# Start-up rework of a GRU and mixture FFN kernel: constant fills, small loads and the mixing table move between engines and queues

A Trainium2 kernel in raw Bass, reviewed for correctness before it was run.

## The reference

~~~python
import numpy as np
import jax
import jax.numpy as jnp
def _softmax(x, axis=-1):
    return jax.nn.softmax(x, axis=axis)
def _gelu(x):
    return jax.nn.gelu(x, approximate=True)
def _silu(x):
    return jax.nn.silu(x)
def _sigmoid(x):
    return jax.nn.sigmoid(x)
def _layernorm(x, axis=-1, eps=1e-05):
    m = jnp.mean(x, axis=axis, keepdims=True)
    v = jnp.var(x, axis=axis, keepdims=True)
    return (x - m) / jnp.sqrt(v + eps)
def _scatter_add(tgt, idx, src, axis=0):
    return tgt.at[idx].add(src)
def _segment_sum(src, seg, n):
    return jax.ops.segment_sum(src, seg, n)
kernel_name = 'mk_adaln_ffn_d1_seqx_r8_ed85ca'
def setup_inputs(seed: int=0):
    np.random.seed(seed)
    _w = jnp.asarray
    def _rec_inputs():
        import jax
        import jax.numpy as jnp
        _rk = jax.random.key(seed)
        x = -1.394e-06 + 0.9999 * jax.random.normal(jax.random.fold_in(_rk, 1), (32, 32, 256), jnp.float32)
        _lenS = 32 - jax.random.randint(jax.random.fold_in(_rk, 7), (32,), 0, max(1, 32 // 4) + 1, jnp.int32)
        _lenS2 = 32 - jax.random.randint(jax.random.fold_in(_rk, 8), (32,), 0, max(1, 32 // 4) + 1, jnp.int32)
        cond_2048 = -0.00499425 + 1.0058 * jax.random.normal(jax.random.fold_in(_rk, 11), (32, 256), jnp.float32)
        return (x, cond_2048)
    x, cond_2048 = _rec_inputs()
    def _L0_cond_setup():
        import jax, jax.numpy as jnp
        import numpy as np
        B, T, D = (16, 128, 256)
        key = jax.random.key(seed)
        k0, k1, k2, k3 = jax.random.split(key, 4)
        scale = 1.0 / np.sqrt(D)
        return {'initial_state': jax.random.normal(k0, (B, D), jnp.float32), 'inputs': jax.random.normal(k1, (B, T, D), jnp.float32), 'W_ih': jax.random.normal(k2, (D, 3 * D), jnp.float32) * scale, 'W_hh': jax.random.normal(k3, (D, 3 * D), jnp.float32) * scale, 'b_ih': jnp.zeros((3 * D,), jnp.float32), 'b_hh': jnp.zeros((3 * D,), jnp.float32)}
    _L0_cond_all = _L0_cond_setup()
    _L0_cond_in = {k: v for k, v in _L0_cond_all.items() if k in ('W_ih', 'W_hh', 'b_ih', 'b_hh')}
    del _L0_cond_all
    def _L0_ffn_setup():
        import jax, jax.numpy as jnp
        import numpy as np
        H = 256
        I = 128
        K = 8
        E = 128
        TOPK = 4
        EPS = 1e-08
        key = jax.random.key(seed)
        ks = jax.random.split(key, 10)
        s = 0.02
        return {'x': jax.random.normal(ks[0], (4, 256, H), jnp.float32), 'w_router': jax.random.normal(ks[1], (H, E), jnp.float32) * s, 'w_gate': jax.random.normal(ks[2], (H, K * I), jnp.float32) * s, 'w_up': jax.random.normal(ks[3], (H, K * I), jnp.float32) * s, 'w_down': jax.random.normal(ks[4], (I, H), jnp.float32) * s, 'amplitudes': jax.random.normal(ks[5], (E, K, 2), jnp.float32) * 0.1, 'expert_scale': jnp.ones((E,), jnp.float32), 'shared_w_gate': jax.random.normal(ks[6], (H, 2 * I), jnp.float32) * s, 'shared_w_up': jax.random.normal(ks[7], (H, 2 * I), jnp.float32) * s, 'shared_w_down': jax.random.normal(ks[8], (2 * I, H), jnp.float32) * s}
    _L0_ffn_all = _L0_ffn_setup()
    _L0_ffn_in = {k: v for k, v in _L0_ffn_all.items() if k in ('w_router', 'w_gate', 'w_up', 'w_down', 'amplitudes', 'expert_scale', 'shared_w_gate', 'shared_w_up', 'shared_w_down')}
    del _L0_ffn_all
    return {'x': x, 'cond_2048': cond_2048, 'L0_cond_W_ih': _L0_cond_in['W_ih'], 'L0_cond_W_hh': _L0_cond_in['W_hh'], 'L0_cond_b_ih': _L0_cond_in['b_ih'], 'L0_cond_b_hh': _L0_cond_in['b_hh'], 'L0_ffn_w_router': _L0_ffn_in['w_router'], 'L0_ffn_w_gate': _L0_ffn_in['w_gate'], 'L0_ffn_w_up': _L0_ffn_in['w_up'], 'L0_ffn_w_down': _L0_ffn_in['w_down'], 'L0_ffn_amplitudes': _L0_ffn_in['amplitudes'], 'L0_ffn_expert_scale': _L0_ffn_in['expert_scale'], 'L0_ffn_shared_w_gate': _L0_ffn_in['shared_w_gate'], 'L0_ffn_shared_w_up': _L0_ffn_in['shared_w_up'], 'L0_ffn_shared_w_down': _L0_ffn_in['shared_w_down']}
def reference(x, cond_2048, L0_cond_W_ih, L0_cond_W_hh, L0_cond_b_ih, L0_cond_b_hh, L0_ffn_w_router, L0_ffn_w_gate, L0_ffn_w_up, L0_ffn_w_down, L0_ffn_amplitudes, L0_ffn_expert_scale, L0_ffn_shared_w_gate, L0_ffn_shared_w_up, L0_ffn_shared_w_down):
    import jax
    import jax.numpy as jnp
    def _L0_cond_ref(initial_state, inputs, W_ih, W_hh, b_ih, b_hh):
        import jax, jax.numpy as jnp
        import numpy as np
        B, T, D = (16, 128, 256)
        def cell(h, x):
            gi = x @ W_ih + b_ih
            gh = h @ W_hh + b_hh
            i_r, i_z, i_n = jnp.split(gi, 3, axis=-1)
            h_r, h_z, h_n = jnp.split(gh, 3, axis=-1)
            r = jax.nn.sigmoid(i_r + h_r)
            z = jax.nn.sigmoid(i_z + h_z)
            n = jnp.tanh(i_n + r * h_n)
            h_new = (1.0 - z) * n + z * h
            return (h_new, h_new)
        xs = jnp.swapaxes(inputs, 0, 1)
        _, hs = jax.lax.scan(cell, initial_state, xs)
        return jnp.swapaxes(hs, 0, 1)
    def _L0_ffn_ref(x, w_router, w_gate, w_up, w_down, amplitudes, expert_scale, shared_w_gate, shared_w_up, shared_w_down):
        import jax, jax.numpy as jnp
        import numpy as np
        H = 256
        I = 128
        K = 8
        E = 128
        TOPK = 4
        EPS = 1e-08
        B, S, _ = x.shape
        T = B * S
        xt = x.reshape(T, H)
        probs = jax.nn.softmax(xt @ w_router, axis=-1)
        topk_p, topk_idx = jax.lax.top_k(probs, TOPK)
        topk_w = topk_p / (jnp.sum(topk_p, axis=-1, keepdims=True) + EPS)
        gate = (xt @ w_gate).reshape(T, K, I)
        up = (xt @ w_up).reshape(T, K, I)
        basis = jax.nn.silu(gate) * up
        p = amplitudes[..., 0] ** 2 + amplitudes[..., 1] ** 2
        mix = p / (jnp.sum(p, axis=-1, keepdims=True) + EPS)
        mix_sel = mix[topk_idx]
        mixed = jnp.einsum('tek,tki->tei', mix_sel, basis)
        down = jnp.einsum('tei,ih->teh', mixed, w_down)
        coeff = topk_w * expert_scale[topk_idx]
        out = jnp.einsum('teh,te->th', down, coeff)
        shared = jax.nn.silu(xt @ shared_w_gate) * (xt @ shared_w_up) @ shared_w_down
        out = out + shared
        return out.reshape(B, S, H)
    x = x + _L0_ffn_ref(_L0_cond_ref(cond_2048, x, L0_cond_W_ih, L0_cond_W_hh, L0_cond_b_ih, L0_cond_b_hh), L0_ffn_w_router, L0_ffn_w_gate, L0_ffn_w_up, L0_ffn_w_down, L0_ffn_amplitudes, L0_ffn_expert_scale, L0_ffn_shared_w_gate, L0_ffn_shared_w_up, L0_ffn_shared_w_down)
    return x
_drawn_inputs = setup_inputs
def setup_inputs(seed=0):
    import zlib
    import numpy as np
    out = dict(_drawn_inputs(seed))
    spreads = {'L0_cond_b_ih': (0.0, 0.8), 'L0_cond_b_hh': (0.0, 0.8), 'L0_ffn_expert_scale': (1.0, 0.6)}
    factors = {'cond_2048': 8.0,
     'L0_cond_W_ih': 8.0,
     'L0_cond_W_hh': 8.0,
     'L0_ffn_w_router': 8.0,
     'L0_ffn_w_gate': 8.0,
     'L0_ffn_w_up': 8.0,
     'L0_ffn_w_down': 8.0,
     'L0_ffn_amplitudes': 8.0,
     'L0_ffn_shared_w_gate': 8.0,
     'L0_ffn_shared_w_up': 8.0,
     'L0_ffn_shared_w_down': 8.0}
    for name, (base, spread) in spreads.items():
        noise = np.random.default_rng([zlib.crc32(name.encode()), seed]).standard_normal(out[name].shape)
        drawn = base * np.exp(spread * noise) if base else spread * noise
        out[name] = jnp.asarray(drawn.astype(out[name].dtype))
    for name, factor in factors.items():
        out[name] = (out[name] * factor).astype(out[name].dtype)
    return out
~~~

## The kernel before

This version passed the check below.

Parts that the change does not touch are left out, as marked.

~~~python
from contextlib import ExitStack
import concourse.bass as bass
from concourse import mybir
F32 = mybir.dt.float32
F32R = mybir.dt.float32r
BF16 = mybir.dt.bfloat16
ALU = mybir.AluOpType
ACT = mybir.ActivationFunctionType
B, T, D = 32, 32, 256
P = 128
Q = 32
NJ = P // Q
FJ = D // NJ
KB = D // P
TC = P // B
NC = T // TC
E, K, I = 128, 8, 128
TOPK, EPS = 4, 1e-8
UW = 256
NU = K * I // UW + 1
RING = 2
NB = 3
LOWEST, HIGHEST = -3.0e38, 3.0e38
FIRST = 2
HN, R, Z, IN = 0, FJ, 2 * FJ, 3 * FJ
HALF = 3 * FJ
GI = 2 * HALF + FJ
WARM = 40
def build(nc, x, cond, w_ih, w_hh, b_ih, b_hh, w_router, w_gate, w_up, w_down, amplitudes, expert_scale,
          sw_gate, sw_up, sw_down, out):
    with ExitStack() as ctx:
        def sb(name, shape, dt=F32):
            return ctx.enter_context(nc.sbuf_tensor(name, shape, dt))
        def bank(name):
            return ctx.enter_context(nc.psum_tensor(name, [P, 512], F32))
        def sem(name):
            return ctx.enter_context(nc.semaphore(name))
# ... lines 38 to 46 left out
        dlo_w = sb("dlo_w", [P, 3, D], F32R)
        bi4 = sb("bi4", [NJ, 3, FJ])
        bh4 = sb("bh4", [NJ, 3, FJ])
        bsum = sb("bsum", [NJ, 3, 4 * FJ])
        bpart = sb("bpart", [NJ, 3, 4 * FJ], BF16)
        bias3 = sb("bias3", [P, 4 * FJ], BF16)
        empty = sb("empty", [P, 2 * P], BF16)
        pick4 = sb("pick4", [NJ, NJ, Q])
        pick = sb("pick", [P, NJ, Q], BF16)
        pick_tok = sb("pick_tok", [P, NJ, P], BF16)
        ident = sb("ident", [P, P])
        ident_r = sb("ident_r", [P, P], F32R)
        wih_hi = sb("wih_hi", [P, KB, 3 * D], F32R)
        wih_lo = sb("wih_lo", [P, KB, 3 * D], F32R)
        amp = sb("amp", [P, K, 2])
        amp2 = sb("amp2", [P, K, 2])
        pk = sb("pk", [P, K])
        psum_k = sb("psum_k", [P, 1])
        prec = sb("prec", [P, 1])
        scale_e = sb("scale_e", [P, 1])
        mix = sb("mix", [P, K])
        xj = sb("xj", [P, T, FJ])
# ... lines 69 to 83 left out
        pre = sb("pre", [P, FJ])
        sc_mul = sb("sc_mul", [P, FJ, 2])
        sc_add = sb("sc_add", [P, FJ, 2])
        sc_out = sb("sc_out", [P, FJ, 2])
# ... lines 88 to 90 left out
        shared = sb("shared", [P, 2, 2 * I])
        lx = sb("lx", [P, E + TOPK])
        v8 = sb("v8", [P, 8])
        keys = sb("keys", [P, 8])
        negmax = sb("negmax", [P, 1])
        ex = sb("ex", [P, E])
        exsum = sb("exsum", [P, 1])
        marked = sb("marked", [P, E + TOPK])
        em = sb("em", [P, E])
        sum4 = sb("sum4", [P, 1])
        den = sb("den", [P, 1])
        rec = sb("rec", [P, 1])
        emT = sb("emT", [P, P])
        coef = sb("coef", [P, 2, K])
        qc = sb("qc", [P, K * I])
        half = sb("half", [P, 4 * I])
        quarter = sb("quarter", [P, 2 * I])
        mixed = sb("mixed", [P, I])
        dhi = sb("dhi", [P, 2, 3, P], F32R)
        dlo = sb("dlo", [P, 2, 3, P], F32R)
        ot = sb("ot", [P, 2, D])
        gates = [bank("gates0"), bank("gates1")]
        unit_bank = [bank(f"unit{n}") for n in range(NB)]
        route = bank("route")
        turned = bank("turned")
        down = bank("down")
        gi_bank = [turned, down]
        LOGITS, EMT, COEF = slice(0, 2 * E), slice(2 * E, 3 * E), slice(3 * E, 3 * E + K)
        last_turned, last_down = gates[1], gates[0]
        ld_bias = sem("ld_bias")
        ld_wih = [sem(f"ld_wih{s}") for s in range(KB)]
        ld_whh = [sem(f"ld_whh{s}") for s in range(KB)]
        ld_h0 = sem("ld_h0")
        ld_x0 = sem("ld_x0")
        ld_x1 = sem("ld_x1")
        ld_x2 = sem("ld_x2")
        ld_xtok = sem("ld_xtok")
        ld_mix = sem("ld_mix")
        ld_routed = sem("ld_routed")
        ld_shared = sem("ld_shared")
        ld_router = sem("ld_router")
        ld_down = sem("ld_down")
        const_ready = sem("const_ready")
        ident_ready = sem("ident_ready")
        wih_split = sem("wih_split")
        xhi_ready = sem("xhi_ready")
        xlo_ready = sem("xlo_ready")
        gi_psum = sem("gi_psum")
        bias_tok_psum = sem("bias_tok_psum")
        bias_tok_ready = sem("bias_tok_ready")
        gi_biased = sem("gi_biased")
        gi_hi = sem("gi_hi")
        gi_lo = sem("gi_lo")
        gi_loaded = [sem(f"gi_loaded{n}") for n in range(RING)]
        omz_ready = sem("omz_ready")
        empty_ready = sem("empty_ready")
        lx_ready = sem("lx_ready")
        tail_mix = sem("tail_mix")
        bias_step = sem("bias_step")
        mix_step = sem("mix_step")
        x_turned = sem("x_turned")
        w_hi = sem("w_hi")
        w_lo = sem("w_lo")
        w_lo_late = sem("w_lo_late")
        gates_ready = sem("gates_ready")
        rz_ready = sem("rz_ready")
        m_ready = sem("m_ready")
        pre_ready = sem("pre_ready")
        n_ready = sem("n_ready")
        blend_ready = sem("blend_ready")
        h_ready = sem("h_ready")
        hT_ready = sem("hT_ready")
        hhalf_ready = sem("hhalf_ready")
        hThi_ready = sem("hThi_ready")
# ... lines 165 to 183 left out
        TOPK_STEPS = 7
        SPLITS = NU + 2
        EARLY_UNITS = 2
        LAST = NC - 1
# ... lines 188 to 193 left out
        def gi_index(n, a):
            return 2 * (n - FIRST) + a
        def gi_due(c, k):
            return [(n, a) for n in range(FIRST, NC) for a in range(2) if gi_slot(n, a) == (c, k)]
        def x_due(c, k):
            early = {FIRST: (0, 0), FIRST + 1: (0, 2)}
            return [n for n in range(FIRST, NC) if early.get(n, (n - 3, 3)) == (c, k)]
        def after(c, k):
            return (c, k - 1) if k else (c - 1, TC - 1)
        def unit_order(p):
            return list(range(NU)) if p < NC - 1 else [NU - 1] + list(range(NU - 1))
        def load_x(queue, t0, t1, loaded):
            for j in range(NJ):
                queue.dma_start(xj[Q * j:Q * (j + 1), t0:t1, :], x[:, t0:t1, FJ * j:FJ * (j + 1)]).then_inc(loaded, 16)
        @block.sync
        def _(sp):
            load_x(sp, 0, TC, ld_x0)
            for s in range(KB):
                sp.dma_start(wih[:, s, :], rows(w_ih, s)).then_inc(ld_wih[s], 16)
            for s in range(KB):
                sp.dma_start(whh[:, s, 0:D], rows(w_hh, s)[:, :, 2 * D:3 * D]).then_inc(ld_whh[s], 16)
                sp.dma_start(whh[:, s, D:3 * D], rows(w_hh, s)[:, :, 0:2 * D]).then_inc(ld_whh[s], 16)
            load_x(sp, TC, 4 * TC, ld_x1)
            for s in range(KB):
                sp.dma_start(rraw[:, s, :], rows(w_router, s)).then_inc(ld_router, 16)
            for g, up, loaded, c0, c1 in ((w_gate, w_up, ld_routed, 0, K * I),
                                          (sw_gate, sw_up, ld_shared, K * I, K * I + 2 * I)):
                for s in range(KB):
                    sp.dma_start(wraw[:, s, 0, c0:c1], rows(g, s)).then_inc(loaded, 16)
                    sp.dma_start(wraw[:, s, 1, c0:c1], rows(up, s)).then_inc(loaded, 16)
            load_x(sp, 4 * TC, T, ld_x2)
            sp.dma_start(draw[:, 0, :], w_down).then_inc(ld_down, 16)
            sp.dma_start(draw[:, 1:3, :], sw_down.rearrange("(s p) n -> p s n", p=P)).then_inc(ld_down, 16)
            for t in range(TC):
                sp.dma_start(xtok[Q * t:Q * (t + 1), :, :],
                             x.rearrange("b (c t) d -> t b c d", t=TC)[t]).then_inc(ld_xtok, 16)
            def relayout(n):
                sp.wait_ge(gi_lo, gi_index(n, 1) + 1)
                if n == FIRST:
                    sp.wait_ge(bias_tok_ready, 6)
                if n >= FIRST + RING:
                    sp.wait_ge(pre_ready, TC * (n - RING + 1))
                for j in range(NJ):
                    sp.dma_start(gi[Q * j:Q * (j + 1), n % RING].bitcast(F32), gi_halves[:, n % 2, j].bitcast(F32))\
                        .then_inc(gi_loaded[n % RING], 16)
            def store(p):
                sp.wait_ge(out_ready, p + 1)
                sp.dma_start(out.rearrange("b (c t) d -> c t b d", t=TC)[p], ot[:, p % 2, :]).then_inc(stored[p % 2], 16)
            relayout(FIRST)
            relayout(FIRST + 1)
            for p in range(NC):
                if FIRST + 2 + p < NC:
                    relayout(FIRST + 2 + p)
                store(p)
            for parity in range(2):
                sp.wait_ge(stored[parity], 16 * (NC // 2))
        @block.gpsimd
        def _(pool):
            for name, dst in ((b_ih, bi4), (b_hh, bh4)):
                pool.dma_start(dst[:, :, :], name.rearrange("(g j c) -> j g c", g=3, j=NJ)).then_inc(ld_bias, 16)
            pool.dma_start(h0[:, :], cond.rearrange("b (j c) -> j b c", j=NJ)).then_inc(ld_h0, 16)
            pool.memset(pick4[:, :, :], 0.0).then_inc(const_ready, 1)
            pool.wait_ge(const_ready, 1)
            pool.affine_select(out=pick4[:, :, :], in_=pick4[:, :, :], compare_op=ALU.not_equal, fill=1.0,
                               base=0, pattern=[[-1, NJ], [0, Q]], channel_multiplier=1).then_inc(const_ready, 1)
            pool.memset(pick[:, :, :], 0.0).then_inc(const_ready, 1)
            pool.dma_start(amp[:, :, :], amplitudes).then_inc(ld_mix, 16)
            pool.dma_start(scale_e[:, :], expert_scale.rearrange("(e o) -> e o", o=1)).then_inc(ld_mix, 16)
            pool.memset(bias3[:, :], 0.0).then_inc(const_ready, 1)
            pool.memset(ident[:, :], 0.0).then_inc(const_ready, 1)
            pool.memset(sc_mul[:, :, :], 0.0).then_inc(const_ready, 1)
            pool.memset(lx[:, E:E + TOPK], LOWEST).then_inc(const_ready, 1)
            pool.memset(keys[:, TOPK:8], LOWEST).then_inc(const_ready, 1)
            pool.memset(pick_tok[:, :, :], 0.0).then_inc(const_ready, 1)
            pool.wait_ge(const_ready, 9)
            for a in range(3):
                for which, width in ((pick, Q), (pick_tok, P)):
                    pool.affine_select(out=which[:, :, :], in_=which[:, :, :], compare_op=ALU.not_equal, fill=1.0,
                                       base=-Q * a, pattern=[[-1, NJ], [0, width]], channel_multiplier=1)\
                        .then_inc(const_ready, 1)
                pool.wait_ge(const_ready, 11 + 2 * a)
            pool.affine_select(out=ident[:, :], in_=ident[:, :], compare_op=ALU.not_equal, fill=1.0,
                               base=0, pattern=[[-1, P]], channel_multiplier=1).then_inc(const_ready, 1)
            def halves(t):
                c, k = t // TC, t % TC
                pool.wait_ge(hT_ready, t + 2)
                if k == 0 and c >= 2:
                    pool.wait_ge(unit_ready, NU * (c - 1))
                pool.tensor_copy(hThi[:, c % 2, :, k, :], hT[:, c % 2, :, k, :]).then_inc(hThi_ready, 1)
                pool.wait_ge(hThi_ready, t + 1)
                pool.tensor_tensor(hTlo[:, c % 2, :, k, :], hT[:, c % 2, :, k, :],
                                   hThi[:, c % 2, :, k, :].bitcast(F32), ALU.subtract).then_inc(hTlo_ready, 1)
            def mix_basis(p):
                pool.wait_ge(coef_ready, p + 1)
                pool.wait_ge(q_ready, NU * p + NU - 1)
                pool.tensor_tensor(qc[:, :].rearrange("p (k i) -> p k i", k=K),
                                   q[:, p % 2, :].rearrange("p (k i) -> p k i", k=K),
                                   coef[:, p % 2, :].rearrange("p (k o) -> p k o", o=1).to_broadcast([P, K, I]),
                                   ALU.mult).then_inc(pool_mix, 1)
                pool.wait_ge(pool_mix, 4 * p + 1)
                pool.tensor_tensor(half[:, :], qc[:, 0:4 * I], qc[:, 4 * I:8 * I], ALU.add).then_inc(pool_mix, 1)
                pool.wait_ge(pool_mix, 4 * p + 2)
                pool.tensor_tensor(quarter[:, :], half[:, 0:2 * I], half[:, 2 * I:4 * I], ALU.add)\
                    .then_inc(pool_mix, 1)
                pool.wait_ge(pool_mix, 4 * p + 3)
                if p >= 1:
                    pool.wait_ge(turned_ready, p)
                pool.tensor_tensor(mixed[:, :], quarter[:, 0:I], quarter[:, I:2 * I], ALU.add)\
                    .then_inc(pool_mix, 1)
            def lo_unit(u):
                pool.wait_ge(w_hi, u + 2)
                cols = slice(UW * u, UW * (u + 1))
# ... lines 306 to 330 left out
            pool.tensor_tensor(wih_lo[:, 1, :], wih[:, 1, :], wih_hi[:, 1, :].bitcast(F32), ALU.subtract)\
                .then_inc(wih_split, 1)
            for c in range(NC):
                for k in range(TC):
                    halves(TC * c + k)
                    if (c, k) == (0, 1):
                        lo_bias()
                    for n, a in gi_due(*after(c, k)):
                        lo_gi(n, a)
                    for n in x_due(c, k):
                        lo_x(n)
                    if c == 1:
                        if k == 0:
                            lo_unit(2)
                            lo_unit(3)
                        if k == 1:
                            lo_unit(4)
                        if k == 3:
                            lo_down()
                    if k == 0 and c >= 2:
                        mix_basis(c - 2)
            mix_basis(LAST - 1)
            scaled = q[:, LAST % 2, :]
            pool.wait_ge(q_ready, NU * LAST + 3)
            pool.tensor_tensor(half[:, 0:2 * I], scaled[:, 0:2 * I], scaled[:, 2 * I:4 * I], ALU.add)\
                .then_inc(tail_mix, 1)
            pool.wait_ge(tail_mix, 1)
            pool.wait_ge(q_ready, NU * LAST + 4)
            pool.tensor_tensor(quarter[:, :], half[:, 0:2 * I], scaled[:, 4 * I:6 * I], ALU.add).then_inc(tail_mix, 1)
        @block.scalar
        def _(act):
            act.wait_ge(const_ready, 16)
            act.activation(ident_r[:, :], ident[:, :], ACT.Copy).then_inc(ident_ready, 1)
            for s in range(KB):
                act.wait_ge(ld_wih[s], 16)
            act.activation(wih_hi[:, :, :], wih[:, :, :], ACT.Copy).then_inc(wih_split, 1)
            def hi_x(n):
                act.wait_ge(x_turned, n)
                if n >= FIRST + 2:
                    act.wait_ge(gi_psum, gi_index(n - 2, 1) + 1)
                act.activation(x_hi[:, n % 2].rearrange("p s b t -> p t s b"),
                               xT[:, TC * n:TC * (n + 1), :].rearrange("p t (s b) -> p t s b", s=KB),
                               ACT.Copy).then_inc(xhi_ready, 1)
            def hi_gi(n, a):
                act.wait_ge(gi_biased, gi_index(n, a) + 1)
                part = gi_halves[:, n % 2, 2 * a:2 * a + 2]
                act.activation(part[:, :, R:IN], part[:, :, HALF + R:HALF + IN].bitcast(F32), ACT.Copy)\
                    .then_inc(gi_hi, 1)
            def copy_bias_tok():
                act.wait_ge(bias_tok_psum, 1)
                for a in range(2):
                    act.activation(bias_tok[:, 2 * a:2 * a + 2, :], gi_bank[a][:, :].rearrange("p (j n) -> p j n", j=2),
                                   ACT.Copy).then_inc(bias_tok_ready, 1)
                act.wait_ge(bias_tok_ready, 2)
                for n in range(2):
                    act.activation(gi_halves[:, n, :, HN:HN + FJ], bias_tok[:, :, HN:HN + FJ], ACT.Copy)\
                        .then_inc(bias_tok_ready, 1)
            def tanh_rz(t):
                act.wait_ge(gates_ready, t + 1)
                act.activation(trz[:, :], gates[t % 2][:, R:R + 2 * FJ], ACT.Tanh, scale=0.5).then_inc(rz_ready, 1)
                act.wait_ge(rz_ready, t + 1)
                act.activation(sc_mul[:, :, 1], trz[:, FJ:2 * FJ], ACT.Copy, bias=0.5, scale=-0.5)\
                    .then_inc(omz_ready, 1)
            def tanh_n(t):
# ... lines 395 to 412 left out
            def softmax_exp(p):
                act.wait_ge(topk_step, TOPK_STEPS * p + 3)
                act.activation(ex[:, :], lx[:, 0:E], ACT.Exp, bias=negmax[:, :], accum_out=exsum[:, :])\
                    .then_inc(ex_ready, 1)
            def copy_emT(p):
# ... lines 418 to 479 left out
        def _(pe):
            def x_part(t):
# ... lines 482 to 484 left out
                for j in range(NJ):
                    which, bias = (pick4[:, j, :], bsum[:, 0, :]) if t == 0 else \
                        (pick[0:2 * Q + NJ, j, :], bias3[0:2 * Q + NJ, :])
                    pe.matmul(g[Q * j:Q * (j + 1), 0:4 * FJ], which, bias,
                              start=True, stop=False, skip_group_check=True)
# ... lines 490 to 496 left out
            def gi_part(n, a):
                dst = gi_bank[a]
                i = gi_index(n, a)
                if i >= 2:
# ... lines 501 to 509 left out
                for s in range(KB):
                    for m, (st, w) in enumerate(((x_hi, wih_hi), (x_hi, wih_lo), (x_lo, wih_hi))):
                        last = pe.matmul(dst[:, :].rearrange("p (j n) -> p j n", j=2)[:, :, R:4 * FJ],
                                         st[:, n % 2, s, :, :].rearrange("p b t -> p (b t)"),
                                         w[:, s, :].rearrange("p (g j c) -> p j g c", g=3, j=NJ)[:, 2 * a:2 * a + 2],
                                         start=(s == 0 and m == 0), stop=(s == KB - 1 and m == 2))
                last.then_inc(gi_psum, 1)
            def bias_for_tokens():
                pe.wait_ge(bias_step, 11)
                for j in range(NJ):
                    last = pe.matmul(gi_bank[j // 2][:, 4 * FJ * (j % 2):4 * FJ * (j % 2 + 1)],
                                     pick_tok[0:2 * Q + NJ, j, :], bias3[0:2 * Q + NJ, :], start=True, stop=True)
                last.then_inc(bias_tok_psum, 1)
            def inject(t):
# ... lines 524 to 529 left out
            def h_part(t):
# ... lines 531 to 540 left out
                last.then_inc(gates_ready, 1)
            def three(dst, p, cols, blocks):
                for s in blocks:
                    for n, (st, w) in enumerate(((hThi, whi), (hThi, wlo), (hTlo, whi))):
                        last = pe.matmul(dst, st[:, p % 2, s, :, :].rearrange("p t b -> p (t b)"), w[:, s, :, cols],
                                         start=(s == 0 and n == 0), stop=(s == KB - 1 and n == 2))
                return last
# ... lines 548 to 574 left out
            def turn_em(p):
                pe.wait_ge(topk_step, TOPK_STEPS * p + 5)
                pe.transpose(route[:, EMT], em[:, :], ident[:, :]).then_inc(emT_turned, 1)
            def coefficients(p):
                if p == 0:
# ... lines 580 to 582 left out
            def turn_hidden(p):
# ... lines 584 to 588 left out
                if p >= 1:
                    pe.wait_ge(dlo_ready, p)
                pe.transpose(turned[:, 0:P], mixed[:, :], ident[:, :])
                pe.transpose(turned[:, P:2 * P], shared[:, p % 2, 0:P], ident[:, :])
                pe.transpose(turned[:, 2 * P:3 * P], shared[:, p % 2, P:2 * P], ident[:, :]).then_inc(turned_ready, 1)
            def project(p):
                n = p + 4
# ... lines 596 to 607 left out
            def last_shared_turned():
                pe.wait_ge(q_ready, NU * LAST + 1)
                for a in range(1, 3):
                    last = pe.transpose(last_turned[:, P * a:P * (a + 1)], shared[:, LAST % 2, P * (a - 1):P * a],
                                        ident[:, :])
                last.then_inc(turned_ready, 1)
            def last_shared_projected():
# ... lines 615 to 619 left out
            def last_mixed():
                pe.wait_ge(tail_mix, 2)
                for n, part in enumerate((quarter[:, 0:I], quarter[:, I:2 * I], q[:, LAST % 2, 6 * I:7 * I],
                                          q[:, LAST % 2, 7 * I:8 * I])):
                    if n == 2:
                        pe.wait_ge(q_ready, NU * NC)
                    last = pe.matmul(last_turned[:, 0:P], part, ident[:, :], start=(n == 0), stop=(n == 3))
                last.then_inc(turned_ready, 1)
                pe.wait_ge(dhi_ready, LAST + 2)
                for n, (st, w) in enumerate(((dhi, dhi_w), (dhi, dlo_w), (dlo, dhi_w))):
                    if n == 2:
                        pe.wait_ge(dlo_ready, LAST + 2)
                    last = pe.matmul(last_down[:, 0:D], st[:, LAST % 2, 0, :], w[:, 0, :],
                                     start=False, stop=(n == 2), skip_group_check=True)
                last.then_inc(down_ready, 1)
            def filler(c, k):
                p = c - 1
                if p >= 0:
                    if k == 0:
                        logits(p)
                        unit(NU * p, range(KB))
                    if k == 1:
                        unit(NU * p + 1, range(KB))
                        unit(NU * p + 2, [0])
                    if k == 2:
                        turn_em(p)
                        unit(NU * p + 2, [1])
                        if p >= 1:
                            turn_hidden(p - 1)
                        unit(NU * p + 3, range(KB))
                        coefficients(p)
                    if k == 3:
                        if p >= 1:
                            project(p - 1)
                        unit(NU * p + 4, range(KB))
                if (c, k) == (0, 0):
                    bias_for_tokens()
                for n, a in gi_due(c, k):
                    gi_part(n, a)
            pe.wait_ge(empty_ready, 1)
            for _ in range(WARM):
                pe.matmul(route[:, 0:2 * P], empty[:, 0:P], empty[:, :], start=True, stop=True)
            pe.wait_ge(const_ready, 2)
            pe.wait_ge(bias_step, 3)
            pe.wait_ge(x_turned, 1)
            x_part(0)
            pe.wait_ge(ident_ready, 1)
            pe.wait_ge(bias_step, 11)
            for c in range(NC):
                for k in range(TC):
                    t = TC * c + k
                    h_part(t)
                    if t + 1 < TC * FIRST:
                        x_part(t + 1)
                    elif t + 1 < T:
                        inject(t + 1)
                    filler(c, k)
            n = NU * LAST
            logits(LAST)
            unit(n, range(KB))
            unit(n + 1, [0])
            turn_em(LAST)
            unit(n + 1, [1])
            unit(n + 2, [0])
            coefficients(LAST)
            last_shared_turned()
            unit(n + 2, [1])
            unit(n + 3, range(KB))
            last_shared_projected()
            turn_hidden(LAST - 1)
            unit(n + 4, range(KB))
            project(LAST - 1)
            last_mixed()
        @block.vector
        def _(dve):
            dve.memset(empty[:, :], 0.0).then_inc(empty_ready, 1)
            dve.wait_ge(ld_bias, 32)
            dve.tensor_copy(bsum[:, 0, HN:HN + FJ], bh4[:, 2, :]).then_inc(bias_step, 1)
            dve.tensor_tensor(bsum[:, 0, R:R + 2 * FJ].rearrange("j (g c) -> j g c", g=2), bi4[:, 0:2, :], bh4[:, 0:2, :],
                              ALU.add).then_inc(bias_step, 1)
            dve.tensor_copy(bsum[:, 0, IN:IN + FJ], bi4[:, 2, :]).then_inc(bias_step, 1)
            dve.wait_ge(bias_step, 3)
            dve.wait_ge(const_ready, 9)
            dve.wait_ge(ld_x0, 16 * NJ)
            dve.transpose(xT[:, 0:TC, :].rearrange("p t f -> p (t f)"),
                          xj[:, 0:TC, :].rearrange("p t f -> p (t f)")).then_inc(x_turned, 1)
            dve.wait_ge(ld_h0, 16)
            dve.transpose(hT0[:, :], h0[:, :]).then_inc(hT_ready, 1)
            dve.tensor_scalar(hhalf[:, :], h0[:, :], 0.5, None, ALU.mult).then_inc(hhalf_ready, 1)
            for a in range(3):
                dve.tensor_copy(bpart[:, a, :], bsum[:, a, :]).then_inc(bias_step, 1)
                dve.wait_ge(bias_step, 4 + 3 * a)
                dve.tensor_copy(bias3[Q * a:Q * a + NJ, :], bpart[:, a, :]).then_inc(bias_step, 1)
                if a < 2:
                    dve.tensor_tensor(bsum[:, a + 1, :], bsum[:, a, :], bpart[:, a, :], ALU.subtract)\
                        .then_inc(bias_step, 1)
                    dve.wait_ge(bias_step, 6 + 3 * a)
            dve.wait_ge(wih_split, 1)
            dve.tensor_tensor(wih_lo[:, 0, :], wih[:, 0, :], wih_hi[:, 0, :].bitcast(F32), ALU.subtract)\
                .then_inc(wih_split, 1)
            def gru_step(t):
                c, k = t // TC, t % TC
                g = gates[t % 2]
                dve.wait_ge(rz_ready, t + 1)
                dve.scalar_tensor_tensor(out=m[:, :], in0=trz[:, 0:FJ], scalar=1.0, in1=g[:, HN:HN + FJ],
                                         op0=ALU.add, op1=ALU.mult).then_inc(m_ready, 1)
                dve.wait_ge(m_ready, t + 1)
                share = g[:, IN:IN + FJ] if c < FIRST else gi[:, c % RING, k, 2 * HALF:GI].bitcast(F32)
                dve.scalar_tensor_tensor(out=pre[:, :], in0=m[:, :], scalar=0.5, in1=share,
                                         op0=ALU.mult, op1=ALU.add).then_inc(pre_ready, 1)
                dve.wait_ge(hhalf_ready, t + 1)
                dve.scalar_tensor_tensor(out=sc_add[:, :, 1], in0=trz[:, FJ:2 * FJ], scalar=1.0, in1=hhalf[:, :],
                                         op0=ALU.add, op1=ALU.mult).then_inc(blend_ready, 1)
                dve.wait_ge(blend_ready, t + 1)
                dve.wait_ge(n_ready, t + 1)
                dve.tensor_tensor_scan(sc_out[:, :, :].rearrange("p f a -> p (f a)"),
                                       sc_mul[:, :, :].rearrange("p f a -> p (f a)"),
                                       sc_add[:, :, :].rearrange("p f a -> p (f a)"),
                                       0.0, ALU.mult, ALU.add).then_inc(h_ready, 1)
# ... lines 739 to 751 left out
            def lo_unit(u):
                dve.wait_ge(w_hi, u + 2)
                cols = slice(UW * u, UW * (u + 1))
                dve.tensor_tensor(wlo[:, :, :, cols], wraw[:, :, :, cols], whi[:, :, :, cols].bitcast(F32),
                                  ALU.subtract).then_inc(w_lo, 1)
            def mixing_table():
                dve.wait_ge(ld_mix, 32)
                dve.tensor_tensor(amp2[:, :, :], amp[:, :, :], amp[:, :, :], ALU.mult).then_inc(mix_step, 1)
                dve.wait_ge(mix_step, 1)
                dve.tensor_tensor(pk[:, :], amp2[:, :, 0], amp2[:, :, 1], ALU.add).then_inc(mix_step, 1)
# ... lines 762 to 767 left out
                dve.wait_ge(mix_step, 5)
                dve.tensor_scalar(mix[:, :], pk[:, :], prec[:, :], scale_e[:, :], ALU.mult, ALU.mult)\
                    .then_inc(mix_step, 1)
            def gated_p1(n):
# ... lines 772 to 777 left out
            def gated_q(n):
# ... lines 779 to 781 left out
                if n % NU == 0 and p >= 2:
                    dve.wait_ge(pool_mix, 4 * (p - 2) + 1)
                dst = q[:, p % 2, UW * u:UW * (u + 1)] if u < NU - 1 else shared[:, p % 2, :]
                dve.scalar_tensor_tensor(out=dst, in0=p1[:, n % 2, :], scalar=0.5, in1=unit_bank[n % NB][:, UW:2 * UW],
                                         op0=ALU.mult, op1=ALU.mult).then_inc(q_ready, 1)
            def scaled_q(u):
# ... lines 788 to 807 left out
            def copy_logits(p):
                dve.wait_ge(logits_ready, p + 1)
                dve.tensor_reduce(lx[:, 0:E], route[:, LOGITS].rearrange("p (a e) -> p e a", a=2), mybir.AxisListType.X,
                                  ALU.add).then_inc(lx_ready, 1)
            def topk_max(p):
                dve.wait_ge(lx_ready, p + 1)
                dve.max(v8[:, :], lx[:, 0:E]).then_inc(topk_step, 1)
            def topk_keys(p):
                dve.wait_ge(topk_step, TOPK_STEPS * p + 1)
                dve.tensor_scalar(negmax[:, :], v8[:, 0:1], -1.0, None, ALU.mult).then_inc(topk_step, 1)
                dve.tensor_copy(keys[:, 0:TOPK], v8[:, 0:TOPK]).then_inc(topk_step, 1)
            def topk_mark(p):
                dve.wait_ge(topk_step, TOPK_STEPS * p + 3)
                dve.match_replace(out=marked[:, :], in_to_replace=keys[:, :], in_values=lx[:, :],
                                  imm_value=HIGHEST).then_inc(topk_step, 1)
            def topk_em(p):
# ... lines 824 to 829 left out
                dve.scalar_tensor_tensor(out=den[:, :], in0=exsum[:, :], scalar=EPS, in1=sum4[:, :],
                                         op0=ALU.mult, op1=ALU.add).then_inc(topk_step, 1)
            def topk_rec(p):
                dve.wait_ge(topk_step, TOPK_STEPS * p + 6)
                dve.reciprocal(rec[:, :], den[:, :]).then_inc(topk_step, 1)
            def scale_coefficients(p):
                dve.wait_ge(topk_step, TOPK_STEPS * (p + 1))
                dve.wait_ge(coef_psum, p + 1)
                dve.tensor_scalar(coef[:, p % 2, :], route[:, COEF], rec[:, :], 0.5 if p == LAST else 1.0,
                                  ALU.mult, ALU.mult).then_inc(coef_ready, 1)
            def lo_turned(p, source, parts, step):
                dve.wait_ge(dhi_ready, step)
                dve.tensor_tensor(dlo[:, p % 2, parts, :], source[:, 0:3 * P].rearrange("p (a b) -> p a b", a=3)[:, parts],
                                  dhi[:, p % 2, parts, :].bitcast(F32), ALU.subtract).then_inc(dlo_ready, 1)
            def residual(p, source):
                dve.wait_ge(down_ready, p + 1)
                if p == 0:
                    dve.wait_ge(ld_xtok, 16 * TC)
                if p >= 2:
                    dve.wait_ge(stored[p % 2], 16 * (p // 2))
                dve.tensor_tensor(ot[:, p % 2, :], source[:, 0:D], xtok[:, p, :], ALU.add).then_inc(out_ready, 1)
            def slot(c, k):
                p = c - 1
                for n, a in gi_due(*after(c, k)):
                    bias_gi(n, a)
                if c == 0:
                    if k == 0:
                        turn_x(TC, 3 * TC, ld_x1)
                    if k == 1:
                        turn_x(3 * TC, 4 * TC, ld_x1)
                        lo_router()
                        mixing_table()
                    if k == 2:
                        lo_unit(0)
                    if k == 3:
                        lo_unit(1)
                elif k == 0:
                    copy_logits(p)
                    topk_max(p)
                    if p >= 1:
                        gated_p1(NU * p - 1)
                    topk_keys(p)
                    if p >= 1:
                        gated_q(NU * p - 1)
                    topk_mark(p)
                elif k == 1:
                    topk_em(p)
                    gated_p1(NU * p)
                    topk_den(p)
                    gated_q(NU * p)
                    topk_rec(p)
                elif k == 2:
                    gated_p1(NU * p + 1)
                    if p >= 1:
                        lo_turned(p - 1, turned, slice(0, 3), p)
                    gated_q(NU * p + 1)
                    scale_coefficients(p)
                elif k == 3:
                    gated_p1(NU * p + 2)
                    gated_p1(NU * p + 3)
                    gated_q(NU * p + 2)
                    gated_q(NU * p + 3)
                    if p >= 1:
                        residual(p - 1, down)
                for n in x_due(c, k):
                    if n >= FIRST + 2:
                        turn_x(TC * n, TC * (n + 1), ld_x2)
            for c in range(NC):
                for k in range(TC):
                    gru_step(TC * c + k)
                    slot(c, k)
            n = NU * LAST
            gated_p1(n - 1)
            copy_logits(LAST)
            gated_q(n - 1)
            topk_max(LAST)
            topk_keys(LAST)
            topk_mark(LAST)
            topk_em(LAST)
# ... lines 909 to 923 left out
_INS = ['x', 'cond_2048', 'L0_cond_W_ih', 'L0_cond_W_hh', 'L0_cond_b_ih', 'L0_cond_b_hh', 'L0_ffn_w_router',
        'L0_ffn_w_gate', 'L0_ffn_w_up', 'L0_ffn_w_down', 'L0_ffn_amplitudes', 'L0_ffn_expert_scale',
        'L0_ffn_shared_w_gate', 'L0_ffn_shared_w_up', 'L0_ffn_shared_w_down']
_OUT = ((B, T, D), 'float32')
def kernel(**inputs):
# ... lines 929 to 934 left out
    for name in _INS:
        a = _np.ascontiguousarray(inputs[name])
        arrays[f"in_{name}_dram"] = a
        args.append(nc.dram_tensor(f"in_{name}_dram", a.shape, _mybir.dt.from_np(a.dtype), kind="ExternalInput").ap())
    shape, dtype = _OUT
    out = nc.dram_tensor("out_0_dram", shape, _mybir.dt.from_np(_np.dtype(dtype)), kind="ExternalOutput").ap()
# ... lines 941 to 944 left out
~~~

## The change

The change shortens the start-up path ahead of the first GRU step. The constant fills move from GpSimd to the Vector engine under a new semaphore `zeroed`, so GpSimd runs only the `affine_select` calls. The bias loads move to the Scalar engine's DMA queue, and the amplitude and expert-scale loads move to the tail of the Sync queue's input loads. Because those two loads now land later, `mixing_table()` runs in slot (1, 1), one step before its result is used.

~~~diff
--- before.py
+++ after.py
@@ -129,8 +129,9 @@
         ld_routed = sem("ld_routed")
         ld_shared = sem("ld_shared")
         ld_router = sem("ld_router")
         ld_down = sem("ld_down")
+        zeroed = sem("zeroed")
         const_ready = sem("const_ready")
         ident_ready = sem("ident_ready")
         wih_split = sem("wih_split")
         xhi_ready = sem("xhi_ready")
@@ -221,8 +222,10 @@
                 for s in range(KB):
                     sp.dma_start(wraw[:, s, 0, c0:c1], rows(g, s)).then_inc(loaded, 16)
                     sp.dma_start(wraw[:, s, 1, c0:c1], rows(up, s)).then_inc(loaded, 16)
             load_x(sp, 4 * TC, T, ld_x2)
+            sp.dma_start(amp[:, :, :], amplitudes).then_inc(ld_mix, 16)
+            sp.dma_start(scale_e[:, :], expert_scale.rearrange("(e o) -> e o", o=1)).then_inc(ld_mix, 16)
             sp.dma_start(draw[:, 0, :], w_down).then_inc(ld_down, 16)
             sp.dma_start(draw[:, 1:3, :], sw_down.rearrange("(s p) n -> p s n", p=P)).then_inc(ld_down, 16)
             for t in range(TC):
                 sp.dma_start(xtok[Q * t:Q * (t + 1), :, :],
@@ -248,31 +251,19 @@
             for parity in range(2):
                 sp.wait_ge(stored[parity], 16 * (NC // 2))
         @block.gpsimd
         def _(pool):
-            for name, dst in ((b_ih, bi4), (b_hh, bh4)):
-                pool.dma_start(dst[:, :, :], name.rearrange("(g j c) -> j g c", g=3, j=NJ)).then_inc(ld_bias, 16)
             pool.dma_start(h0[:, :], cond.rearrange("b (j c) -> j b c", j=NJ)).then_inc(ld_h0, 16)
-            pool.memset(pick4[:, :, :], 0.0).then_inc(const_ready, 1)
-            pool.wait_ge(const_ready, 1)
+            pool.wait_ge(zeroed, 1)
             pool.affine_select(out=pick4[:, :, :], in_=pick4[:, :, :], compare_op=ALU.not_equal, fill=1.0,
                                base=0, pattern=[[-1, NJ], [0, Q]], channel_multiplier=1).then_inc(const_ready, 1)
-            pool.memset(pick[:, :, :], 0.0).then_inc(const_ready, 1)
-            pool.dma_start(amp[:, :, :], amplitudes).then_inc(ld_mix, 16)
-            pool.dma_start(scale_e[:, :], expert_scale.rearrange("(e o) -> e o", o=1)).then_inc(ld_mix, 16)
-            pool.memset(bias3[:, :], 0.0).then_inc(const_ready, 1)
-            pool.memset(ident[:, :], 0.0).then_inc(const_ready, 1)
-            pool.memset(sc_mul[:, :, :], 0.0).then_inc(const_ready, 1)
-            pool.memset(lx[:, E:E + TOPK], LOWEST).then_inc(const_ready, 1)
-            pool.memset(keys[:, TOPK:8], LOWEST).then_inc(const_ready, 1)
-            pool.memset(pick_tok[:, :, :], 0.0).then_inc(const_ready, 1)
-            pool.wait_ge(const_ready, 9)
+            pool.wait_ge(zeroed, 4)
             for a in range(3):
                 for which, width in ((pick, Q), (pick_tok, P)):
                     pool.affine_select(out=which[:, :, :], in_=which[:, :, :], compare_op=ALU.not_equal, fill=1.0,
                                        base=-Q * a, pattern=[[-1, NJ], [0, width]], channel_multiplier=1)\
                         .then_inc(const_ready, 1)
-                pool.wait_ge(const_ready, 11 + 2 * a)
+                pool.wait_ge(const_ready, 3 + 2 * a)
             pool.affine_select(out=ident[:, :], in_=ident[:, :], compare_op=ALU.not_equal, fill=1.0,
                                base=0, pattern=[[-1, P]], channel_multiplier=1).then_inc(const_ready, 1)
             def halves(t):
                 c, k = t // TC, t % TC
@@ -358,9 +349,11 @@
             pool.wait_ge(q_ready, NU * LAST + 4)
             pool.tensor_tensor(quarter[:, :], half[:, 0:2 * I], scaled[:, 4 * I:6 * I], ALU.add).then_inc(tail_mix, 1)
         @block.scalar
         def _(act):
-            act.wait_ge(const_ready, 16)
+            for name, dst in ((b_ih, bi4), (b_hh, bh4)):
+                act.dma_start(dst[:, :, :], name.rearrange("(g j c) -> j g c", g=3, j=NJ)).then_inc(ld_bias, 16)
+            act.wait_ge(const_ready, 8)
             act.activation(ident_r[:, :], ident[:, :], ACT.Copy).then_inc(ident_ready, 1)
             for s in range(KB):
                 act.wait_ge(ld_wih[s], 16)
             act.activation(wih_hi[:, :, :], wih[:, :, :], ACT.Copy).then_inc(wih_split, 1)
@@ -658,9 +651,9 @@
                     gi_part(n, a)
             pe.wait_ge(empty_ready, 1)
             for _ in range(WARM):
                 pe.matmul(route[:, 0:2 * P], empty[:, 0:P], empty[:, :], start=True, stop=True)
-            pe.wait_ge(const_ready, 2)
+            pe.wait_ge(const_ready, 1)
             pe.wait_ge(bias_step, 3)
             pe.wait_ge(x_turned, 1)
             x_part(0)
             pe.wait_ge(ident_ready, 1)
@@ -692,15 +685,22 @@
             last_mixed()
         @block.vector
         def _(dve):
             dve.memset(empty[:, :], 0.0).then_inc(empty_ready, 1)
+            for zeros in (pick4, pick, pick_tok):
+                dve.memset(zeros[:, :, :], 0.0).then_inc(zeroed, 1)
+            dve.memset(ident[:, :], 0.0).then_inc(zeroed, 1)
+            dve.memset(bias3[:, :], 0.0).then_inc(zeroed, 1)
+            dve.memset(sc_mul[:, :, :], 0.0).then_inc(zeroed, 1)
+            dve.memset(lx[:, E:E + TOPK], LOWEST).then_inc(zeroed, 1)
+            dve.memset(keys[:, TOPK:8], LOWEST).then_inc(zeroed, 1)
             dve.wait_ge(ld_bias, 32)
             dve.tensor_copy(bsum[:, 0, HN:HN + FJ], bh4[:, 2, :]).then_inc(bias_step, 1)
             dve.tensor_tensor(bsum[:, 0, R:R + 2 * FJ].rearrange("j (g c) -> j g c", g=2), bi4[:, 0:2, :], bh4[:, 0:2, :],
                               ALU.add).then_inc(bias_step, 1)
             dve.tensor_copy(bsum[:, 0, IN:IN + FJ], bi4[:, 2, :]).then_inc(bias_step, 1)
             dve.wait_ge(bias_step, 3)
-            dve.wait_ge(const_ready, 9)
+            dve.wait_ge(zeroed, 8)
             dve.wait_ge(ld_x0, 16 * NJ)
             dve.transpose(xT[:, 0:TC, :].rearrange("p t f -> p (t f)"),
                           xj[:, 0:TC, :].rearrange("p t f -> p (t f)")).then_inc(x_turned, 1)
             dve.wait_ge(ld_h0, 16)
@@ -857,9 +857,8 @@
                         turn_x(TC, 3 * TC, ld_x1)
                     if k == 1:
                         turn_x(3 * TC, 4 * TC, ld_x1)
                         lo_router()
-                        mixing_table()
                     if k == 2:
                         lo_unit(0)
                     if k == 3:
                         lo_unit(1)
@@ -873,8 +872,10 @@
                         gated_q(NU * p - 1)
                     topk_mark(p)
                 elif k == 1:
                     topk_em(p)
+                    if p == 0:
+                        mixing_table()
                     gated_p1(NU * p)
                     topk_den(p)
                     gated_q(NU * p)
                     topk_rec(p)
~~~

## The check

The check is the build for the chip, then a run in the instruction-level simulator with its race detector on. The run must end, and the outputs must be finite and agree with the reference within bounds. The ways it can end:

A. it passes
B. a data race: two accesses to the same memory (SBUF, PSUM or DRAM) that nothing orders, a PSUM bank conflict among them
C. a semaphore race: a wait that different increments can meet, or an increment or clear that is not ordered with a wait and can change what the wait sees
D. deadlock or hang: instructions wait on each other for ever, whether the build finds the cycle, the simulator stops, or the run times out
E. NaN or inf turns up in an output or on the way
F. wrong values: finite, but they differ from the reference by more than the check allows
G. a read of memory that was never written or still holds another tile's data, or an access out of bounds
H. the build refuses the kernel: no space, an operand or instruction that the hardware rules do not allow, or a check of the builder such as low-precision accumulation
I. the chip stops the program with an error

## The review, before the run

**Semaphore counts, `const_ready`.** GpSimd now increments it once for `pick4`, six times in the loop over `pick` and `pick_tok`, and once for `ident`, which makes 8.
- The loop waits `3 + 2 * a` ask for 3, 5 and 7. The counts at those points are 1+2, 1+4 and 1+6.
- The Scalar engine's `act.wait_ge(const_ready, 8)` therefore includes the `ident` select.
- The Tensor engine's `pe.wait_ge(const_ready, 1)` is met by the `pick4` select, the first increment of a single in-order engine. The old wait for 2 had the same form, with ungated GpSimd increments behind it.

**Semaphore counts, `zeroed`.** Vector increments it in the order `pick4` 1, `pick` 2, `pick_tok` 3, `ident` 4, `bias3` 5, `sc_mul` 6, `lx` 7, `keys` 8.
- GpSimd waits for 1 before `pick4`, and for 4 before `pick`, `pick_tok` and later `ident`. Each in-place select follows its own fill.
- Vector waits for 8 itself before the first `transpose`.
- No other engine increments `zeroed`.

**Fills that `const_ready` no longer covers.** `bias3`, `sc_mul`, `lx` and `keys` used to be ordered for the Scalar engine by its wait for 16. The new wait for 8 implies only `zeroed` ≥ 4. This is the first place to suspect.
- `sc_mul`: Scalar writes `sc_mul[:, :, 1]` in `tanh_rz(0)` after `gates_ready`. That comes from `h_part(0)`, which follows `pe.wait_ge(x_turned, 1)`. The `x_turned` increment comes from a Vector transpose issued after `dve.wait_ge(zeroed, 8)`. The chain is closed. Vector's own scan reads column 0 after the same wait.
- `bias3`: Vector's three partial copies come after the wait for 8. The Tensor engine reads it after `bias_step` 11.
- `lx`: Scalar reads only `lx[:, 0:E]`, disjoint from the filled columns. `match_replace` reads the rest on Vector.
- `keys` is used only on Vector.
- `pick` and `pick_tok` are first read after `pe.wait_ge(ident_ready, 1)`, which carries `const_ready` 8.

**Moved DMAs.**
- The two bias loads keep 16 each on `ld_bias` against a wait for 32. They have three dimensions and a contiguous run of 64 floats, with no cast or accumulate, so the Scalar queue may carry them. The DMA skill page restricts cast and accumulate to GpSimd.
- `amp` and `scale_e` keep 16 each on `ld_mix` against 32. On Sync they precede every wait in that program, since the first is inside `relayout(FIRST)`. They cannot be held up by a consumer.
- `h0` stays on GpSimd.

**`mixing_table` at slot (1, 1).** It runs once, under `p == 0`. Its inputs arrive by DMA, and the visible steps stay on Vector, with absolute waits on `mix_step`.
- The consumer is `coefficients(0)` in `filler(1, 2)`.
- Before that point the Tensor engine runs `h_part(6)`, which needs `gru_step(5)`. That step precedes slot (1, 1) on Vector.
- Vector needs nothing from `coefficients(0)` until `scale_coefficients(0)` in slot (1, 2). There is no cycle.
- Its scratch (`amp2`, `pk`, `psum_k`, `prec`, `mix`) is separate from the top-k scratch between whose steps it now runs. The shown steps touch no PSUM.

**Deadlock at start.** Vector's fills wait for nothing. GpSimd waits on Vector, Scalar waits on GpSimd, and Vector next waits on DMAs issued at the head of the Scalar queue, ahead of that engine's first wait. No loop exists.

**Build rules and numerics.** Vector already fills the bf16 `empty`, so the new fills are ordinary. Fill values and shapes are unchanged, and no arithmetic changes. One more semaphore stays below the 256 on the core, of which some are reserved.

**Least trusted place.** It is the omitted code. A hidden wait on the old `const_ready` numbering above 8 would hang, and a hidden use of `mix` before `filler(1, 2)` could stall, hang or race. All visible `const_ready` waits are renumbered, and the shown call order puts `coefficients(0)` first at (1, 2).

Chances: A 93%, B 2%, C 1%, D 2%, E 0.3%, F 0.5%, G 0.5%, H 0.5%, I 0.2%.

Forecast: A.

## The result

The version passed the check.

## Which parts matter

Each of these was run through the same check:

- the change without its part at lines 225 to 268 (from `sp.dma_start(draw[:, 0, :], w_down).then_inc(ld_down, 16)`) of the kernel before: failed with a data race ("RaceCondition: Single-core race (core 0) / WRITE(bi4) without proper synchronization with prior op WRITE(bi4) that updates ld_bias to 16, but this WRITE only waited on ld_bias >= 0. Both are SDMA packets (numbered per (queue, engine) ring, over the whole run, in the order their producers registered them): prior is packets on HWDGE queue of Activation (qActDynamicHW) engines 0,1,2,3 (#0 on engine 0); current is packets on SWDGE queue 0 (qPoolDynamic) engines 0,1,2,3 (#0 on engine 0): different DMA queues, and nothing but a waited semaphore orders packets ")
- the change without its part at lines 274 to 362 (from `pool.wait_ge(const_ready, 11 + 2 * a)`) of the kernel before: deadlocked ("DeadlockException: Deadlock detected! / simulate(): machine quiescent with 9 timeline(s) still parked — deadlock: /   core 0 I-158: parked on SemWait { wait: SyncWait { sync_type: semaphore, id: 116, ant_name: Some("const_ready"), wait_mode: sem_ge_imm, wait_value: Some(11), wait_reg: None }, receive_overhead_ns: 8 }")
- the change without its part at lines 696 to 702 (from `dve.wait_ge(ld_bias, 32)`) of the kernel before: deadlocked ("DeadlockException: Deadlock detected! / simulate(): machine quiescent with 6 timeline(s) still parked — deadlock: /   core 0 I-147: parked on SemWait { wait: SyncWait { sync_type: semaphore, id: 115, ant_name: Some("zeroed"), wait_mode: sem_ge_imm, wait_value: Some(1), wait_reg: None }, receive_overhead_ns: 8 }")

## Why

The change passes because every new count matches its waits, and every consumer that lost cover from `const_ready` gets it from another chain. Three runs with a part left out show that the renumbering and the moves belong together.

**GpSimd selects.** GpSimd raises `const_ready` once for `pick4`, six times in the loop `for a in range(3)`, and once for `ident`, which makes 8. Before the three waits `3 + 2 * a` (3, 5, 7) the counts can reach 1+2, 1+4 and 1+6. Each in-place select on `pick` or `pick_tok` therefore follows the previous one.

With the old waits and the new increments, the count at the first wait is 3 while `11 + 2 * a` asks for 11. The run without lines 274 to 362 reports a timeline parked on `const_ready` with wait value 11. The wait stands in the loop and the `ident` increment stands after it on the same engine. Even a finished program would reach only 8, so the wait can never be met. That part of the change also holds the Scalar queue's bias loads, so the run lacks them as well.

**Fills.** Vector raises `zeroed` in the order `pick4`, `pick`, `pick_tok`, `ident`, `bias3`, `sc_mul`, `lx`, `keys`. GpSimd's waits for 1 and 4 match the first fill and the first four. Placing the `ident` fill fifth would leave `pool.wait_ge(zeroed, 4)` too low for it (not run).

Without lines 696 to 702 the fills are missing from Vector. In code order GpSimd meets `pool.wait_ge(zeroed, 1)` before any select, and nothing raises `zeroed`. The tool reports a timeline parked on `zeroed` at 1.

**Cover for the other four fills.** `act.wait_ge(const_ready, 8)` now implies only `zeroed` ≥ 4, which leaves out `bias3`, `sc_mul`, `lx` and `keys`.
- For `sc_mul`, Scalar's write in `tanh_rz` follows `gates_ready`. The Tensor engine reaches `h_part` only after `pe.wait_ge(x_turned, 1)`. Vector issues that transpose after `dve.wait_ge(zeroed, 8)`.
- Vector's own copies into `bias3` come after the same wait.
- The filled columns of `lx` and `keys` are used on Vector, after the same wait. In the shown code Scalar reads only `lx[:, 0:E]`.

**Bias loads.** The Scalar queue issues both, 16 each on `ld_bias`, against `dve.wait_ge(ld_bias, 32)`. The loads have to leave GpSimd at the same time. With lines 225 to 268 unchanged, both queues write `bi4`, and the tool reports `WRITE(bi4) without proper synchronization`. It adds that `nothing but a waited semaphore orders packets` on different queues.

**Mixing table.** It runs once, under `if p == 0`, in slot (1, 1). Its loads are issued on Sync before the first wait there. In Vector's order it comes before `scale_coefficients(0)` in slot (1, 2), which waits for `coef_psum`. Had it stood after that call, Vector would wait for a product that needs the table, with the table still behind it (not run).

**Not settled.** No run isolates the moved `mixing_table()` call, the lowered `pe.wait_ge(const_ready, 1)`, or the Sync loads on their own. The body of `coefficients` is partly left out, so its wait on the table is inferred. The pass of the whole is the evidence for these.

## On a chip

The pass does not show whether the start-up is shorter on a chip, which was the aim of the change; nothing shown measures it. The order of Vector's reads after the two bias loads rests on the Trainium skill's page "DMA: Bandwidth & Descriptors": a DMA from the Scalar queue on fewer than 16 engines raises part of its 16 at once, so only the full 32 on `ld_bias` shows that both have landed, and the code waits for 32.

## The review in hindsight

The forecast was right. The deciding step was the one headed "Fills that `const_ready` no longer covers", where the review saw that "The new wait for 8 implies only `zeroed` ≥ 4" and then traced `sc_mul` through `gates_ready`, `x_turned` and `dve.wait_ge(zeroed, 8)`.

The counts it gave for `const_ready` and `zeroed` agree with the two deadlocked runs: 3 increments before the first loop wait, and no source for `zeroed` but Vector's fills. It confirmed that the bias loads keep 16 each against 32, but left unsaid what the first left-out run shows: keeping the loads on GpSimd as well would race on `bi4`.

Its doubt about omitted code was proportionate, since the visible lines could not close whether `coefficients(0)` is the first use of `mix`.

## What to carry to other kernels

When increments move from one semaphore to another, recount every wait on both: in two of the runs above, leaving one side of the renumbering out parked an engine for ever. Then list each buffer the old, larger wait covered and find the chain that orders it now. When a DMA moves to another engine's queue, remove it from the old one in the same change, because two queues writing one tile are unordered without a waited semaphore.
